# A change to a kernel

A Trainium2 kernel in Tile for eight cores. Each change is traced through the code before it is run; then its result is given, and at the end why.

## The inputs

From the reference program:

~~~python
kernel_name = 'mk_flamingo_gated_d1_seqx_r8_91030b'
~~~

The reference program's inputs, by name, type and shape, before any split over the cores:

~~~text
x: bfloat16 [16, 256, 128]
ctx_512: bfloat16 [16, 1601, 64]
g_xattn: bfloat16 [1]
g_ffn: bfloat16 [1]
L0_xattn_Wk: bfloat16 [128, 128]
L0_xattn_bk: bfloat16 [128]
L0_xattn_Wq: bfloat16 [128, 128]
L0_xattn_bq: bfloat16 [128]
L0_xattn_Wv: bfloat16 [128, 128]
L0_xattn_bv: bfloat16 [128]
L0_xattn_Wck: bfloat16 [64, 128]
L0_xattn_bck: bfloat16 [128]
L0_xattn_Wcq: bfloat16 [128, 128]
L0_xattn_bcq: bfloat16 [128]
L0_xattn_Wcv: bfloat16 [64, 128]
L0_xattn_bcv: bfloat16 [128]
L0_xattn_Wp: bfloat16 [128, 128]
L0_xattn_bp: bfloat16 [128]
L0_ffn_rw1: bfloat16 [128, 512]
L0_ffn_rb1: bfloat16 [512]
L0_ffn_rw2: bfloat16 [512, 8]
L0_ffn_rb2: bfloat16 [8]
L0_ffn_w1: bfloat16 [8, 128, 512]
L0_ffn_b1: bfloat16 [8, 512]
L0_ffn_w2: bfloat16 [8, 512, 128]
L0_ffn_b2: bfloat16 [8, 128]
~~~

## The kernel

This version passes the check below.

~~~python
import contextlib
from collections import deque
import concourse.bass as bass
import concourse.tile as tile
from concourse import mybir
BF = mybir.dt.bfloat16
F32 = mybir.dt.float32
I32 = mybir.dt.int32
ALU = mybir.AluOpType
ACT = mybir.ActivationFunctionType
AX = mybir.AxisListType
PSUM = bass.MemoryType.PSUM
MESH = ("core_a", "core_b", "hbm")
H, D, C, T = 16, 8, 128, 256
NB = 2
UB = 12
LAG = 2
SC = 1.0 / (8.0 ** 0.5)
SAFE = 70.0
def input_shard_spec():
    return {"x": (MESH, None, None), "ctx_512": (MESH, None, None)}
def kernel(tc, ins, outs):
    nc = tc.nc
    out = outs[0]
    V, S, G, PE, SP = nc.vector, nc.scalar, nc.gpsimd, nc.tensor, nc.sync
    with contextlib.ExitStack() as st:
        cp = st.enter_context(tc.tile_pool(name="const", bufs=1))
        wk = st.enter_context(tc.tile_pool(name="work", bufs=2))
        pp = st.enter_context(tc.tile_pool(name="probs", bufs=8))
        hp = st.enter_context(tc.tile_pool(name="hp", bufs=6))
        pa = st.enter_context(tc.tile_pool(name="pa", bufs=1, space=PSUM))
        banks = {nm: pa.tile([128, 512], F32, name=nm) for nm in ("acc", "bg")}
        slots = {"acc": (3, 144), "bg": (1, 512)}
        ps_stack = contextlib.ExitStack()
        ps = ps_stack.enter_context(tc.tile_pool(name="ps", bufs=2, space=PSUM))
        def sc_tile(name):
            return ps.tile([128, UB, 128], F32, name=name, tag="sc")
        def carve(bank, shape, dt, slot=0):
            w = slots[bank][1]
            lo = slot * w
            cols = 1
            for d in shape[1:]:
                cols *= d
            ap = banks[bank][0:shape[0], lo:lo + w]
            if dt != F32:
                ap = ap.bitcast(dt)
            ap = ap[:, 0:cols]
            if len(shape) == 3:
                ap = ap.rearrange("p (a b) -> p a b", b=shape[2])
            elif len(shape) == 4:
                ap = ap.rearrange("p (a b c) -> p a b c", b=shape[2], c=shape[3])
            return ap
        def bg_tile(shape, dt, name):
            return carve("bg", shape, dt)
        def acc_tile(shape, dt, slot):
            return carve("acc", shape, dt, slot)
        x_sb = cp.tile([128, 4, C], BF, name="x_sb")
        x_v = ins["x"][:].rearrange("b s c -> (b s) c").rearrange("(t p) c -> p t c", p=128)
        ctx = [cp.tile([128, 13, 64], BF, name=f"ctx{b}") for b in range(NB)]
        Wckv = cp.tile([128, 2, 256], BF, name="Wckv")
        def load_ctx(b, eng):
            eng.dma_start(out=ctx[b][:, 0:12, :], in_=ins["ctx_512"][b, 0:1536, :].rearrange("(p k) c -> p k c", k=12))
        def load_ctx_tail(b, eng):
            eng.dma_start(out=ctx[b][0:65, 12, :], in_=ins["ctx_512"][b, 1536:1601, :])
        def load_w(nm, eng, rows=128, cols=128):
            t = cp.tile([rows, cols], BF, name="w_" + nm)
            eng.dma_start(out=t[:], in_=ins[nm][:, :])
            return t
        def load_col(nm, eng):
            t = cp.tile([128, 1], BF, name="c_" + nm)
            eng.dma_start(out=t[:], in_=ins[nm][:].unsqueeze(1))
            return t
        SP.dma_start(out=x_sb[:, 0, :], in_=x_v[:, 0, :])
        load_ctx(0, SP)
        warm = cp.tile([128, 1], F32, name="warm")
        V.memset(warm[:], 0.0)
        S.activation(out=warm[:], in_=warm[:], func=ACT.Exp)
        for hf in range(2):
            S.dma_start(out=Wckv[64 * hf:64 * hf + 64, hf, 0:128], in_=ins["L0_xattn_Wck"][:, :])
            V.memset(Wckv[64 - 64 * hf:128 - 64 * hf, hf, :], 0.0)
        Wcq = load_w("L0_xattn_Wcq", SP)
        bck = load_col("L0_xattn_bck", SP)
        bcq = load_col("L0_xattn_bcq", SP)
        load_ctx_tail(0, SP)
        for hf in range(2):
            SP.dma_start(out=Wckv[64 * hf:64 * hf + 64, hf, 128:256], in_=ins["L0_xattn_Wcv"][:, :])
        SP.dma_start(out=x_sb[:, 1:4, :], in_=x_v[:, 1:4, :])
        Wq = load_w("L0_xattn_Wq", SP)
        bq = load_col("L0_xattn_bq", SP)
        Wk = load_w("L0_xattn_Wk", SP)
        bk = load_col("L0_xattn_bk", SP)
        Wv = load_w("L0_xattn_Wv", SP)
        load_ctx(1, SP)
        load_ctx_tail(1, SP)
        Wp = load_w("L0_xattn_Wp", SP)
        bv = load_col("L0_xattn_bv", SP)
        bcv = load_col("L0_xattn_bcv", SP)
        g2 = cp.tile([128, 2], BF, name="g2")
        SP.dma_start(out=g2[:, 0:1], in_=ins["g_xattn"][:].unsqueeze(0).broadcast_to([128, 1]))
        SP.dma_start(out=g2[:, 1:2], in_=ins["g_ffn"][:].unsqueeze(0).broadcast_to([128, 1]))
        bp = cp.tile([1, 128], BF, name="bp")
        SP.dma_start(out=bp[:], in_=ins["L0_xattn_bp"][:].unsqueeze(0))
        rb2 = cp.tile([1, 8], BF, name="rb2")
        SP.dma_start(out=rb2[:], in_=ins["L0_ffn_rb2"][:].unsqueeze(0))
        b2 = cp.tile([8, 128], BF, name="b2")
        SP.dma_start(out=b2[:], in_=ins["L0_ffn_b2"][:, :])
        w1raw = cp.tile([128, 9, 512], BF, name="w1raw")
        w127 = cp.tile([128, 9, 512], BF, name="w127")
        SP.dma_start(out=w1raw[:, 8, :], in_=ins["L0_ffn_rw1"][:, :])
        SP.dma_start(out=w127[:, 8, :], in_=ins["L0_ffn_rw1"][127:128, :].broadcast_to([128, 512]))
        SP.dma_start(out=w1raw[:, 0:8, :], in_=ins["L0_ffn_w1"][:].rearrange("e c h -> c e h"))
        SP.dma_start(out=w127[:, 0:8, :], in_=ins["L0_ffn_w1"][:].rearrange("e c h -> c e h")[127:128].broadcast_to([128, 8, 512]))
        w2 = cp.tile([128, 8, 4, C], BF, name="w2")
        for e in range(8):
            SP.dma_start(out=w2[:, e], in_=ins["L0_ffn_w2"][e].rearrange("(k p) c -> p k c", p=128))
        rw2 = cp.tile([128, 4, 8], BF, name="rw2")
        SP.dma_start(out=rw2[:], in_=ins["L0_ffn_rw2"][:].rearrange("(k p) e -> p k e", p=128))
        hmask = cp.tile([128, H], F32, name="hmask")
        G.memset(hmask[:], 1.0)
        G.affine_select(out=hmask[:], in_=hmask[:], pattern=[[-8, H]], compare_op=ALU.is_ge, fill=0.0, base=0, channel_multiplier=1)
        G.affine_select(out=hmask[:], in_=hmask[:], pattern=[[8, H]], compare_op=ALU.is_ge, fill=0.0, base=7, channel_multiplier=-1)
        hm = cp.tile([128, H, 128], BF, name="hm")
        for h0 in range(0, H, 8):
            S.copy(out=hm[:, h0:h0 + 8, :], in_=hmask[:, h0:h0 + 8].unsqueeze(2).broadcast_to([128, 8, 128]))
        hmb = cp.tile([128, H], BF, name="hmb")
        ident = cp.tile([128, 128], BF, name="ident")
        V.memset(ident[:], 1.0)
        G.affine_select(out=ident[:], in_=ident[:], pattern=[[-1, 128]], compare_op=ALU.is_equal, fill=0.0, base=0, channel_multiplier=1)
        zer = cp.tile([128, 512], BF, name="zer")
        V.memset(zer[:], 0.0)
        ones1 = cp.tile([1, 128], BF, name="ones1")
        G.memset(ones1[:], 1.0)
        twos1 = cp.tile([1, 128], BF, name="twos1")
        G.memset(twos1[:], 2.0)
        v9c = [cp.tile([128, 12, H, 9], BF, name=f"v9c{b}") for b in range(NB)]
        v9s = cp.tile([128, 4, H, 9], BF, name="v9s")
        v9t = [cp.tile([128, 8, 2, 9], BF, name=f"v9t{b}") for b in range(NB)]
        v9l = [cp.tile([16, H, 9], BF, name=f"v9l{b}") for b in range(NB)]
        G.memset(v9c[0][:, :, :, 8:9], 1.0)
        for b in range(NB):
            G.memset(v9t[b][:], 0.0)
            for u in range(2):
                G.memset(v9t[b][64 * u:64 * u + 64, :, u, 8:9], 1.0)
        G.memset(v9s[:, :, :, 8:9], 1.0)
        G.memset(v9c[1][:, :, :, 8:9], 1.0)
        G.tensor_copy(out=hmb[:], in_=hmask[:])
        yfix = cp.tile([128, 4, C], BF, name="yfix")
        G.memset(yfix[:], 0.0)
        fixm = cp.tile([128, C], I32, name="fixm")
        G.memset(fixm[:], 0)
        causal = cp.tile([128, 128], F32, name="causal")
        G.memset(causal[:], 0.0)
        G.affine_select(out=causal[:], in_=causal[:], pattern=[[-1, 128]], compare_op=ALU.is_ge, fill=-1e30, base=0, channel_multiplier=1)
        def ln_parts(src, dst, n, tagp):
            mv = cp.tile([128, n, 2], F32, name=tagp + "mv")
            var = cp.tile([128, n], F32, name=tagp + "var")
            y = cp.tile([128, n], F32, name=tagp + "y")
            tmp = cp.tile([128, n], F32, name=tagp + "tmp")
            sts = cp.tile([128, n, 6], F32, name=tagp + "st")
            def stats():
                for t in range(n):
                    V.bn_stats(out=sts[:, t, :], in_=src(t))
                for t in range(n):
                    V.bn_aggr(out=mv[:, t, :], in_=sts[:, t, :])
            def guess():
                V.tensor_scalar(out=var[:], in0=mv[:, :, 1], scalar1=1e-5, scalar2=None, op0=ALU.add)
                V.tensor_scalar(out=y[:].bitcast(I32), in0=var[:].bitcast(I32), scalar1=1, scalar2=None, op0=ALU.logical_shift_right)
                V.tensor_scalar(out=y[:].bitcast(I32), in0=y[:].bitcast(I32), scalar1=-1, scalar2=0x5F3759DF, op0=ALU.mult, op1=ALU.add)
            def newton():
                V.tensor_mul(out=tmp[:], in0=y[:], in1=y[:])
                V.scalar_tensor_tensor(out=tmp[:], in0=tmp[:], scalar=-0.5, in1=var[:], op0=ALU.mult, op1=ALU.mult)
                V.scalar_tensor_tensor(out=y[:], in0=tmp[:], scalar=1.5, in1=y[:], op0=ALU.add, op1=ALU.mult)
            def norm():
                for t in range(n):
                    V.tensor_scalar(out=dst(t), in0=src(t), scalar1=mv[:, t, 0:1], scalar2=y[:, t:t + 1], op0=ALU.subtract, op1=ALU.mult)
            return [stats, lambda: [guess(), newton()], newton, norm]
        def layer_norm(src, dst, n, tagp):
            for f in ln_parts(src, dst, n, tagp):
                f()
        xn = cp.tile([128, 4, C], BF, name="xn")
        xT = cp.tile([128, 512], BF, name="xT")
        bias_f = {}
        def fcol(nm, col):
            t = cp.tile([128, 1], F32, name="f_" + nm)
            V.tensor_copy(out=t[:], in_=col[:])
            bias_f[nm] = t
        kT = cp.tile([128, 512], BF, name="kT")
        qT = cp.tile([128, 512], BF, name="qT")
        cqT = cp.tile([128, 512], BF, name="cqT")
        cqbd = [cp.tile([128, H, 128], BF, name=f"cqbd{t}") for t in range(4)]
        qbd = [cp.tile([128, H, 128], BF, name=f"qbd{t}") for t in range(4)]
        def transpose_x(t0, n):
            p = bg_tile([128, n * 128], BF, "ptx")
            for t in range(t0, t0 + n):
                PE.transpose(out=p[:, (t - t0) * 128:(t - t0 + 1) * 128], in_=xn[:, t, :], identity=ident[:])
            V.tensor_copy(out=xT[:, t0 * 128:(t0 + n) * 128], in_=p)
        def proj(W, bias, dst, lo, n):
            p = bg_tile([128, 512], F32, "pproj")
            PE.matmul(p[:, 0:n], W[:], xT[:, lo:lo + n], start=True, stop=True)
            V.tensor_scalar(out=dst[:, lo:lo + n], in0=p[:, 0:n], scalar1=bias_f[bias][:], scalar2=None, op0=ALU.add)
        def blockdiag(dst, src, t, h0, n):
            V.tensor_tensor(out=dst[t][:, h0:h0 + n, :], in0=src[:, t * 128:(t + 1) * 128].unsqueeze(1).broadcast_to([128, n, 128]), in1=hm[:, h0:h0 + n, :], op=ALU.mult)
        def vproj():
            p = bg_tile([128, 4, 128], F32, "pv")
            for t in range(4):
                PE.matmul(p[:, t, :], xT[:, t * 128:(t + 1) * 128], Wv[:], start=True, stop=True)
            V.tensor_copy(out=v9s[:, :, :, 0:8], in_=p.rearrange("p t (h d) -> p t h d", d=8))
        cT = [cp.tile([128, 7, 128], BF, name=f"cT{b}") for b in range(NB)]
        ckT = [cp.tile([128, 1601], BF, name=f"ckT{b}") for b in range(NB)]
        klbd = [cp.tile([128, H], BF, name=f"klbd{b}") for b in range(NB)]
        Pm = [cp.tile([16, 256], BF, name=f"Pm{b}") for b in range(NB)]
        def copy(eng, out, in_):
            if eng is S:
                S.copy(out=out, in_=in_)
            else:
                eng.tensor_copy(out=out, in_=in_)
        def ctx_tr(b, pt, eng):
            for m in range(6):
                PE.transpose(out=pt[:, m, :], in_=ctx[b][:, 2 * m:2 * m + 2, :].rearrange("p k c -> p (k c)"), identity=ident[:])
            if b:
                PE.transpose(out=pt[0:64, 6, 0:65], in_=ctx[b][0:65, 12, :], identity=ident[0:65, 0:65])
            copy(eng, cT[b][:, 0:6, :], pt[:, 0:6, :])
            if b:
                copy(eng, cT[b][0:64, 6, 0:65], pt[0:64, 6, 0:65])
        def ctx_k(b, lo, hi, p, eng):
            a = lo
            while a < hi:
                hf, m = divmod(a, 6)
                w = min(4, hi - a, 6 - m)
                PE.matmul(p[:, (a - lo) * 128:(a - lo + w) * 128], Wckv[:, hf, 0:128], cT[b][:, m:m + w, :], start=True, stop=True)
                a += w
            o = ckT[b][:, lo * 128:hi * 128]
            if eng is S:
                S.activation(out=o, in_=p[:, 0:(hi - lo) * 128], func=ACT.Identity, bias=bias_f["bck"][:])
            else:
                V.tensor_scalar(out=o, in0=p[:, 0:(hi - lo) * 128], scalar1=bias_f["bck"][:], scalar2=None, op0=ALU.add)
        def ctx_v(b, j0):
            p = bg_tile([128, 4, 128], F32, "pcv")
            for j in range(j0, j0 + 4):
                hf, m = divmod(j, 6)
                PE.matmul(p[:, j - j0, :], cT[b][:, m, :], Wckv[:, hf, 128:256], start=True, stop=True)
            V.tensor_copy(out=v9c[b][:, j0:j0 + 4, :, 0:8], in_=p.rearrange("p j (h d) -> p j h d", d=8))
        def ctx_tr_tail(b):
            pt = bg_tile([128, 128], BF, "ptt")
            PE.transpose(out=pt[0:64, 0:65], in_=ctx[b][0:65, 12, :], identity=ident[0:65, 0:65])
            V.tensor_copy(out=cT[b][0:64, 6, 0:65], in_=pt[0:64, 0:65])
        def ctx_tail(b):
            cl = wk.tile([64, 16], BF, name="cl", tag="cl")
            V.tensor_copy(out=cl[:], in_=cT[b][0:64, 6, 64:65].broadcast_to([64, 16]))
            p = bg_tile([128, 512], F32, "ptail")
            PE.matmul(p[:, 0:65], Wckv[0:64, 0, 0:128], cT[b][0:64, 6, 0:65], start=True, stop=True)
            for hf in range(2):
                PE.matmul(p[64 * hf:64 * hf + 64, 128:256], cT[b][0:64, 6, 0:64], Wckv[0:64, 0, 128:256], start=True, stop=True)
            PE.matmul(p[0:16, 256:384], cl[:], Wckv[0:64, 0, 128:256], start=True, stop=True)
            V.tensor_scalar(out=ckT[b][:, 1536:1601], in0=p[:, 0:65], scalar1=bias_f["bck"][:], scalar2=None, op0=ALU.add)
            for u in range(2):
                V.tensor_copy(out=v9t[b][64 * u:64 * u + 64, :, u, 0:8], in_=p[64 * u:64 * u + 64, 128 + 64 * u:192 + 64 * u].rearrange("p (h d) -> p h d", d=8))
            V.tensor_tensor(out=v9l[b][:, :, 0:8], in0=p[0:16, 256:384].rearrange("p (h d) -> p h d", d=8), in1=ident[0:16, 0:16].unsqueeze(2).broadcast_to([16, H, 8]), op=ALU.mult)
            V.tensor_copy(out=v9l[b][:, :, 8], in_=ident[0:16, 0:16])
            klf = wk.tile([128, 1], F32, name="klf", tag="klf")
            V.tensor_copy(out=klf[:], in_=ckT[b][:, 1600:1601])
            V.tensor_scalar(out=klbd[b][:], in0=hmask[:], scalar1=klf[:], scalar2=None, op0=ALU.mult)
        def mini(b):
            p = bg_tile([16, 256], F32, "pmini")
            PE.matmul(p[:], klbd[b][:], cqT[:, b * T:(b + 1) * T], start=True, stop=True)
            S.activation(out=Pm[b][:], in_=p[:], func=ACT.Exp, scale=SC)
        cksq = [cp.tile([128, 1601], BF, name=f"cksq{b}") for b in range(NB)]
        sq = cp.tile([128, 3, 512], BF, name="sq")
        mxs = cp.tile([128, 8, H], BF, name="mxs")
        safe = cp.tile([1, 1], I32, name="safe")
        def square_ctx(b):
            G.tensor_mul(out=cksq[b][:], in0=ckT[b][:], in1=ckT[b][:])
        def square_x():
            for i, src in enumerate((kT, cqT, qT)):
                G.tensor_mul(out=sq[:, i, :], in0=src[:], in1=src[:])
        def bound_ctx(b):
            p = bg_tile([128, 13, H], F32, "pbc")
            for j in range(13):
                lo = min(j * 128, 1601 - 128)
                PE.matmul(p[:, j, :], cksq[b][:, lo:lo + 128], hmb[:], start=True, stop=True)
            V.tensor_reduce(out=mxs[:, b, :], in_=p.rearrange("p j h -> p h j"), axis=AX.X, op=ALU.max)
        def bound_x():
            p = bg_tile([128, 12, H], F32, "pbx")
            for i in range(3):
                for t in range(4):
                    PE.matmul(p[:, 4 * i + t, :], sq[:, i, t * 128:(t + 1) * 128], hmb[:], start=True, stop=True)
            V.tensor_reduce(out=mxs[:, 2:8, :], in_=p.rearrange("p (g c) h -> p g h c", c=2), axis=AX.X, op=ALU.max)
        col = cp.tile([128, 1], BF, name="col")
        def bound_col():
            p = bg_tile([128, 128], BF, "pbt")
            PE.transpose(out=p, in_=mxs[:].rearrange("p g h -> p (g h)"), identity=ident[:])
            V.tensor_reduce(out=col[:], in_=p, axis=AX.X, op=ALU.max)
        def bound_flag():
            p = bg_tile([1, 128], F32, "pbr")
            PE.matmul(p, col[:], ident[:], start=True, stop=True)
            row = wk.tile([1, 128], F32, name="brow", tag="brow")
            V.tensor_copy(out=row[:], in_=p)
            pr = wk.tile([1, 64], F32, name="bprod", tag="bprod")
            V.tensor_mul(out=pr[:], in0=row[:, 0:64], in1=row[:, 64:128])
            mx = wk.tile([1, 1], F32, name="bmax", tag="bmax")
            V.tensor_reduce(out=mx[:], in_=pr[:], axis=AX.X, op=ALU.max)
            V.tensor_scalar(out=safe[:], in0=mx[:], scalar1=(SAFE / SC) ** 2, scalar2=None, op0=ALU.is_le)
        def true_max_attention():
            V.memset(fixm[:], 1)
            for b in range(NB):
                v9f = wk.tile([65, H, 9], BF, name="v9f", tag="v9f")
                p = bg_tile([65, 128], F32, "pvf")
                PE.matmul(p, cT[b][0:64, 6, 0:65], Wckv[0:64, 0, 128:256], start=True, stop=True)
                V.tensor_copy(out=v9f[:, :, 0:8], in_=p.rearrange("p (h d) -> p h d", d=8))
                V.memset(v9f[:, :, 8:9], 1.0)
                for t in (2 * b, 2 * b + 1):
                    ys = []
                    for kind in ("s", "c"):
                        nk = 12 if kind == "c" else t % 2 + 1
                        tail = 65 if kind == "c" else 0
                        y = wk.tile([128, H, 8], F32, name="yf" + kind, tag="yf" + kind)
                        for h in range(H):
                            q = (cqbd if kind == "c" else qbd)[t][:, h, :]
                            kk = ckT[b][:, 0:1536] if kind == "c" else kT[:, b * T:b * T + nk * 128]
                            s = ps.tile([128, UB * 128], F32, name="sf", tag="sc")
                            for lo in range(0, nk * 128, 512):
                                hi = min(lo + 512, nk * 128)
                                PE.matmul(s[:, lo:hi], q, kk[:, lo:hi], start=True, stop=True)
                            m = wk.tile([128, 2], F32, name="mf", tag="mf")
                            if kind == "s":
                                sv = wk.tile([128, 256], F32, name="svf", tag="svf")
                                V.tensor_copy(out=sv[:, 0:nk * 128], in_=s[:, 0:nk * 128])
                                V.tensor_add(out=sv[:, nk * 128 - 128:nk * 128], in0=sv[:, nk * 128 - 128:nk * 128], in1=causal[:])
                            else:
                                sv = s
                            V.tensor_reduce(out=m[:, 0:1], in_=sv[:, 0:nk * 128], axis=AX.X, op=ALU.max)
                            if tail:
                                pt = bg_tile([128, 65], F32, "ptf")
                                PE.matmul(pt, q, ckT[b][:, 1536:1601], start=True, stop=True)
                                V.tensor_reduce(out=m[:, 1:2], in_=pt, axis=AX.X, op=ALU.max)
                                V.tensor_max(out=m[:, 0:1], in0=m[:, 0:1], in1=m[:, 1:2])
                            V.tensor_scalar(out=m[:, 0:1], in0=m[:, 0:1], scalar1=-SC, scalar2=None, op0=ALU.mult)
                            P = wk.tile([128, 13 * 128], BF, name="Pf", tag="Pf")
                            S.activation(out=P[:, 0:nk * 128], in_=sv[:, 0:nk * 128], func=ACT.Exp, scale=SC, bias=m[:, 0:1])
                            if tail:
                                S.activation(out=P[:, 1536:1601], in_=pt, func=ACT.Exp, scale=SC, bias=m[:, 0:1])
                            pT = ps.tile([128, 13, 128], BF, name="pTf", tag="sc")
                            for j in range(nk):
                                PE.transpose(out=pT[:, j, :], in_=P[:, j * 128:(j + 1) * 128], identity=ident[:])
                            if tail:
                                PE.transpose(out=pT[0:65, 12, :], in_=P[:, 1536:1601], identity=ident[:])
                            PT = wk.tile([128, 13, 128], BF, name="PTf", tag="PTf")
                            V.tensor_copy(out=PT[:, 0:nk, :], in_=pT[:, 0:nk, :])
                            if tail:
                                V.tensor_copy(out=PT[0:65, 12, :], in_=pT[0:65, 12, :])
                            o = bg_tile([128, 9], F32, "of")
                            for j in range(nk):
                                v = v9c[b][:, j, h, :] if kind == "c" else v9s[:, 2 * b + j, h, :]
                                PE.matmul(o, PT[:, j, :], v, start=(j == 0), stop=(j == nk - 1 and not tail))
                            if tail:
                                PE.matmul(o, PT[0:65, 12, :], v9f[:, h, :], start=False, stop=True)
                            r = wk.tile([128, 1], F32, name="rf", tag="rf")
                            V.reciprocal(out=r[:], in_=o[:, 8:9])
                            V.tensor_scalar(out=y[:, h, :], in0=o[:, 0:8], scalar1=r[:], scalar2=None, op0=ALU.mult)
                        ys.append(y)
                    V.tensor_add(out=yfix[:, t, :], in0=ys[0][:].rearrange("p h d -> p (h d)"), in1=ys[1][:].rearrange("p h d -> p (h d)"))
        tg = cp.tile([128, 2], F32, name="tg")
        def gates():
            S.activation(out=tg[:], in_=g2[:], func=ACT.Tanh)
        w1p = cp.tile([128, 9, 512], BF, name="w1p")
        def prep_w1():
            for e in (8, 0, 1, 2, 3, 4, 5, 6, 7):
                G.tensor_sub(out=w1p[:, e, :], in0=w1raw[:, e, :], in1=w127[:, e, :])
            SP.dma_start(out=w1p[127:128, 8, :], in_=ins["L0_ffn_rb1"][:].unsqueeze(0))
            SP.dma_start(out=w1p[127:128, 0:8, :], in_=ins["L0_ffn_b1"][:, :].unsqueeze(0))
        crow = cp.tile([1, 128], BF, name="crow")
        bs = cp.tile([128, 1], BF, name="bs")
        def prep_small():
            V.tensor_add(out=bs[:], in0=bv[:], in1=bcv[:])
            V.tensor_scalar(out=htf[:], in0=tg[:, 1:2], scalar1=0.5, scalar2=None, op0=ALU.mult)
        def prep_crow():
            p = bg_tile([1, 128], F32, "pcr")
            PE.matmul(p[:], bs[:], Wp[:], start=True, stop=True)
            V.tensor_add(out=crow[:], in0=p[:], in1=bp[:])
        x2 = cp.tile([128, 4, C], F32, name="x2")
        xn2 = cp.tile([128, 4, C], BF, name="xn2")
        x2T = [cp.tile([128, 128], BF, name=f"x2T{t}") for t in range(4)]
        ysc = {}
        def normalise(t, kind, acc):
            rec = wk.tile([128, H], F32, name="rec", tag="rec")
            V.reciprocal(out=rec[:], in_=acc[:, :, 8])
            y = wk.tile([128, H, 8], F32, name="y" + kind, tag="y" + kind)
            V.tensor_mul(out=y[:], in0=acc[:, :, 0:8], in1=rec[:].unsqueeze(2).broadcast_to([128, H, 8]))
            ysc[t, kind] = y
            if t < 3:
                V.memset(acc, 0.0)
        def chain(t):
            st_ = {}
            def a():
                y = wk.tile([128, C], BF, name="yb", tag="yb")
                V.tensor_add(out=y[:], in0=ysc[t, "c"][:].rearrange("p h d -> p (h d)"), in1=ysc[t, "s"][:].rearrange("p h d -> p (h d)"))
                V.copy_predicated(out=y[:], mask=fixm[:], data=yfix[:, t, :])
                st_["y"] = y
            def b():
                pt = bg_tile([128, 128], BF, "pty")
                PE.transpose(out=pt, in_=st_["y"][:], identity=ident[:])
                yT = wk.tile([128, 128], BF, name="yT", tag="yT")
                V.tensor_copy(out=yT[:], in_=pt)
                st_["yT"] = yT
            def c():
                need("crow")
                po = bg_tile([128, 128], F32, "po")
                PE.matmul(po, st_["yT"][:], Wp[:], start=True, stop=False)
                PE.matmul(po, ones1[:], crow[:], start=False, stop=True)
                V.scalar_tensor_tensor(out=x2[:, t, :], in0=po, scalar=tg[:, 0:1], in1=x_sb[:, t, :], op0=ALU.mult, op1=ALU.add)
                lp[0]()
            lp = ln_parts(lambda _: x2[:, t, :], lambda _: xn2[:, t, :], 1, f"ln2{t}")
            def c2():
                lp[1]()
            def c3():
                lp[2]()
                lp[3]()
                V.memset(xn2[:, t, 127:128], 1.0)
            def d():
                p2 = bg_tile([128, 128], BF, "pt2")
                PE.transpose(out=p2, in_=xn2[:, t, :], identity=ident[:])
                V.tensor_copy(out=x2T[t][:], in_=p2)
            return [a, b, c, c2, c3, d]
        out_sb = cp.tile([128, 4, C], BF, name="out_sb")
        oacc = cp.tile([128, 4, C], F32, name="oacc")
        we = cp.tile([128, 4, 8], F32, name="we")
        htf = cp.tile([128, 1], F32, name="htf")
        def router(t, h, half):
            r = {}
            def a():
                pl = bg_tile([128, 8], F32, "pl")
                for k in range(4):
                    PE.matmul(pl, h()[:, k, :], rw2[:, k, :], start=(k == 0), stop=False)
                PE.matmul(pl, ones1[:] if half == 1.0 else twos1[:], rb2[:], start=False, stop=True)
                lg = wk.tile([128, 8], F32, name="lg", tag="lg")
                V.tensor_copy(out=lg[:], in_=pl)
                mx = wk.tile([128, 8], F32, name="mx", tag="mx")
                V.max(out=mx[:], in_=lg[:])
                dd = wk.tile([128, 1], F32, name="dd", tag="dd")
                V.tensor_sub(out=dd[:], in0=mx[:, 0:1], in1=mx[:, 1:2])
                r.update(lg=lg, mx=mx, dd=dd)
            def b():
                th = wk.tile([128, 1], F32, name="th", tag="th")
                S.activation(out=th[:], in_=r["dd"][:], func=ACT.Tanh, scale=0.5 * half)
                thf = wk.tile([128, 1], F32, name="thf", tag="thf")
                V.tensor_scalar(out=thf[:], in0=th[:], scalar1=tg[:, 1:2], scalar2=None, op0=ALU.mult)
                p2f = wk.tile([128, 1], F32, name="p2f", tag="p2f")
                V.tensor_scalar(out=p2f[:], in0=thf[:], scalar1=-0.5, scalar2=htf[:], op0=ALU.mult, op1=ALU.add)
                wa = wk.tile([128, 8], F32, name="wa", tag="wa")
                wb = wk.tile([128, 8], F32, name="wb", tag="wb")
                V.tensor_scalar(out=wa[:], in0=r["lg"][:], scalar1=r["mx"][:, 1:2], scalar2=p2f[:], op0=ALU.is_ge, op1=ALU.mult)
                V.tensor_scalar(out=wb[:], in0=r["lg"][:], scalar1=r["mx"][:, 0:1], scalar2=thf[:], op0=ALU.is_ge, op1=ALU.mult)
                web = wk.tile([128, 8], BF, name="web", tag="web")
                V.tensor_add(out=web[:], in0=wa[:], in1=wb[:])
                V.tensor_add(out=we[:, t, :], in0=wa[:], in1=wb[:])
                r["web"] = web
            def c():
                pw = bg_tile([8, 128], BF, "pw")
                PE.transpose(out=pw, in_=r["web"][:], identity=ident[:])
                weT = wk.tile([8, 128], BF, name="weT", tag="weT")
                V.tensor_copy(out=weT[:], in_=pw)
                r["weT"] = weT
            def d():
                pq = bg_tile([128, 128], F32, "pq")
                PE.matmul(pq, r["weT"][:], b2[:], start=True, stop=True)
                V.tensor_add(out=oacc[:, t, :], in0=pq, in1=x2[:, t, :] if t < 3 else oacc[:, t, :])
            return [a, b, c, d]
        def router_early(t):
            r = {}
            def hidden():
                p = bg_tile([128, 4, 128], F32, "phe")
                for k in range(4):
                    PE.matmul(p[:, k, :], w1p[:, 8, k * 128:(k + 1) * 128], x2T[t][:], start=True, stop=True)
                r["p"] = p
                mid["v"] = True
            def act():
                r["h"] = hp.tile([128, 4, 128], BF, name="hse", tag="hse", bufs=2)
                th = hp.tile([128, 4, 128], BF, name="tht", tag="tht", bufs=2)
                S.activation(out=th[:], in_=r["p"], func=ACT.Tanh, scale=0.5)
                V.scalar_tensor_tensor(out=r["h"][:], in0=th[:], scalar=1.0, in1=r["p"], op0=ALU.add, op1=ALU.mult)
                mid["v"] = False
            ra, rb, rc, rd = router(t, lambda: r["h"], 0.5)
            return [[(hidden, 1), (act, "pre"), (ra, 1), (rb, "pre"), (rc, 1), (rd, 1)]]
        out_v = out[:].rearrange("b s c -> (b s) c").rearrange("(r t p) c -> p r t c", r=8, p=128)
        def gather(t0, n):
            every = cp.tile([128, 8, n * C], BF, name=f"every{t0}")
            with tc.collective(replica_groups=[list(range(8))], shared_outs=[every[:]], sems=1) as cc:
                (recv,) = cc.sems
                cc.remote_dma_broadcast_einops(every[:], out_sb[:, t0:t0 + n, :].rearrange("p t c -> p (t c)"), remote_sem=recv, repeat="R p f -> S p R f")
                cc.wait_inc(recv, 16, acquire=[every[:]])
            for t in range(n):
                SP.dma_start(out=out_v[:, :, t0 + t, :], in_=every[:, :, t * C:(t + 1) * C])
        bgq = deque()
        cur = deque()
        side = deque()
        done = set()
        clock = {"side": 0}
        mid = {"v": False}
        def add(fn, *args, label=None, w=1):
            bgq.append([(fn, args, label, w)])
        def add_group(fns):
            bgq.append([(f, (), None, w) for f, w in fns])
        def peek():
            if not cur and bgq:
                cur.extend(bgq.popleft())
            return cur[0][3] if cur else None
        def step():
            if peek() is None:
                return 1
            fn, args, label, w = cur.popleft()
            fn(*args)
            if label:
                done.add(label)
            return w
        def pump_pre():
            if peek() == "pre":
                step()
                return True
            return False
        def pump():
            clock["side"] += 1
            if "guard" in done and side and (clock["side"] >= 2 or not (cur or bgq)) and not mid["v"]:
                clock["side"] = 0
                f = side.popleft()
                f()
                return
            for _ in range(2):
                if peek() == "pre" or step():
                    break
        def flush():
            while cur or bgq or side:
                if side and not mid["v"]:
                    f = side.popleft()
                    f()
                step()
        def need(label):
            while label not in done:
                step()
        def keep_warm(n, src):
            for _ in range(n):
                PE.matmul(banks["acc"][:], zer[:, 0:128], src, start=True, stop=True, skip_group_check=True)
        ms = contextlib.ExitStack()
        ms.enter_context(tc.manual_schedule(engines={mybir.EngineType.PE, mybir.EngineType.Activation, mybir.EngineType.DVE}))
        keep_warm(6, zer[:])
        layer_norm(lambda _: x_sb[:, 0, :], lambda _: xn[:, 0, :], 1, "ln1a")
        pt0 = ps.tile([128, 6, 128], BF, name="pt0", tag="sc")
        for m in range(6):
            PE.transpose(out=pt0[:, m, :], in_=ctx[0][:, 2 * m:2 * m + 2, :].rearrange("p k c -> p (k c)"), identity=ident[:])
        S.copy(out=cT[0][:, 0:2, :], in_=pt0[:, 0:2, :])
        S.copy(out=cT[0][:, 2:6, :], in_=pt0[:, 2:6, :])
        keep_warm(1, ctx[0][:, 0:8, :])
        fcol("bck", bck)
        transpose_x(0, 1)
        pk0 = ps.tile([128, 768], F32, name="pk0", tag="sc")
        ctx_k(0, 0, 2, pk0, S)
        fcol("bcq", bcq)
        proj(Wcq, "bcq", cqT, 0, 128)
        PE.matmul(pk0[:, 512:768], Wckv[:, 0, 0:128], cT[0][:, 4:6, :], start=True, stop=True)
        PE.matmul(pk0[:, 256:512], Wckv[:, 0, 0:128], cT[0][:, 2:4, :], start=True, stop=True)
        S.activation(out=ckT[0][:, 256:768], in_=pk0[:, 256:768], func=ACT.Identity, bias=bias_f["bck"][:])
        keep_warm(3, cT[0][:, 0:4, :])
        for h0 in range(0, 16, 4):
            blockdiag(cqbd, cqT, 0, h0, 4)
        def bgk():
            return bg_tile([128, 512], F32, "pkh")
        lp = ln_parts(lambda t: x_sb[:, 1 + t, :], lambda t: xn[:, 1 + t, :], 3, "ln1b")
        add(ctx_v, 0, 0, label="cv0_0")
        add(lp[0], w=0)
        add(lambda: ctx_k(0, 6, 10, bgk(), V), label="ck0_6")
        add(lp[1], w=0)
        add(ctx_v, 0, 4, label="cv0_4")
        add(lp[2], w=0)
        add(lambda: ctx_k(0, 10, 12, bgk(), V), label="ck0_10")
        add(lp[3], w=0)
        add(ctx_v, 0, 8, label="cv0_8")
        add(ctx_tr_tail, 0)
        add(transpose_x, 1, 3)
        add(ctx_tail, 0)
        add(proj, Wcq, "bcq", cqT, 128, 384, label="tail0")
        add(lambda: [fcol("bq", bq), fcol("bk", bk)], w=0)
        add(proj, Wk, "bk", kT, 0, 512)
        add(proj, Wq, "bq", qT, 0, 512)
        add(vproj)
        add(mini, 0, label="mini0")
        for h0 in range(0, 16, 8):
            add(blockdiag, qbd, qT, 0, h0, 8, label="self0" if h0 else None, w=0)
        for h0 in range(0, 16, 8):
            add(blockdiag, qbd, qT, 1, h0, 8, label="self1" if h0 else None, w=0)
        for h0 in range(0, 16, 8):
            add(blockdiag, cqbd, cqT, 1, h0, 8, label="cross1" if h0 else None, w=0)
        add(lambda: [square_ctx(0), square_x()], w=0)
        add(gates, w="pre")
        add(lambda: ctx_tr(1, bg_tile([128, 7, 128], BF, "ptb"), V))
        add(prep_small, w=0)
        add(lambda: ctx_k(1, 0, 4, bgk(), V))
        add(prep_crow, label="crow")
        add(lambda: ctx_k(1, 4, 8, bgk(), V))
        add(lambda: ctx_k(1, 8, 12, bgk(), V))
        add(ctx_tail, 1, label="tail1")
        add(square_ctx, 1, w=0)
        add(bound_ctx, 0)
        add(bound_x)
        add(ctx_v, 1, 0)
        add(bound_ctx, 1)
        add(ctx_v, 1, 4)
        add(bound_col)
        add(ctx_v, 1, 8)
        add(bound_flag, label="flag")
        add(mini, 1, label="mini1")
        for t in (2, 3):
            for nm, dst, src in (("self", qbd, qT), ("cross", cqbd, cqT)):
                for h0 in range(0, 16, 8):
                    add(blockdiag, dst, src, t, h0, 8, label=f"{nm}{t}" if h0 else None, w=0)
        add(prep_w1, w=0)
        done.add("cross0")
        blocks = []
        for t in range(4):
            sl = ([(t, "s0", 0, h) for h in range(H)] if t % 2 else []) + [(t, "sd", 0, h) for h in range(H)]
            cl = [(t, "c", j, h) for j in range(12) for h in range(H)] + [(t, "x", 0, h) for h in range(8)]
            blocks += cl + sl if t == 0 else sl + cl
        left = {}
        for t, kind, j, h in blocks:
            k = (t, "s" if kind[0] == "s" else "c")
            left[k] = left.get(k, 0) + 1
        accs = {}
        def get_acc(t, k):
            if (t, k) not in accs:
                acc = acc_tile([128, H, 9], F32, 0 if k == "c" else (1 if t else 2))
                accs[t, k] = acc
            return accs[t, k]
        def scores(unit):
            s = sc_tile("s")
            i = 0
            while i < len(unit):
                t, kind, j, h = unit[i]
                b = t // 2
                n = 1
                while i + n < len(unit) and (i + n) % 4 and unit[i + n] == (t, kind, j, h + n):
                    n += 1
                if kind == "c":
                    need(f"cross{t}")
                    if b == 0 and j >= 6:
                        need("ck0_6" if j < 10 else "ck0_10")
                    PE.matmul(s[:, i:i + n, :], ckT[b][:, j * 128:j * 128 + 128], cqbd[t][:, h:h + n, :], start=True, stop=True)
                elif kind == "x":
                    need(f"tail{b}")
                    for u in range(2):
                        PE.matmul(s[64 * u:64 * u + 64, i:i + n, :], ckT[b][:, 1536:1600], cqbd[t][:, 8 * u + h:8 * u + h + n, :], start=True, stop=True)
                else:
                    need(f"self{t}")
                    k0 = b * T if kind == "s0" else t * 128
                    PE.matmul(s[:, i:i + n, :], kT[:, k0:k0 + 128], qbd[t][:, h:h + n, :], start=True, stop=True)
                i += n
            return s
        def mask(unit, P):
            i = 0
            while i < len(unit):
                n = 1
                if unit[i][1] == "sd":
                    while i + n < len(unit) and unit[i + n][1] == "sd":
                        n += 1
                    G.affine_select(out=P[:, i:i + n, :], in_=P[:, i:i + n, :], pattern=[[0, n], [1, 128]], compare_op=ALU.is_ge, fill=0.0, base=0, channel_multiplier=-1)
                i += n
        def pvs(unit, P):
            ended = []
            for i, (t, kind, j, h) in enumerate(unit):
                b = t // 2
                k = "s" if kind[0] == "s" else "c"
                acc = get_acc(t, k)
                if kind == "c":
                    if b == 0:
                        need(f"cv0_{j // 4 * 4}")
                    PE.matmul(acc[:, h, :], P[:, i, :], v9c[b][:, j, h, :], start=False, stop=False, skip_group_check=True)
                elif kind == "x":
                    if h == 0:
                        need(f"mini{b}")
                        PE.matmul(acc.rearrange("p h d -> p (h d)"), Pm[b][:, (t % 2) * 128:(t % 2) * 128 + 128], v9l[b][:].rearrange("p h d -> p (h d)"), start=False, stop=False, skip_group_check=True)
                    PE.matmul(acc.rearrange("p (u h) d -> p u h d", u=2)[:, :, h, :], P[:, i, :], v9t[b][:, h], start=False, stop=False, skip_group_check=True)
                else:
                    kt = 2 * b if kind == "s0" else t
                    PE.matmul(acc[:, h, :], P[:, i, :], v9s[:, kt, h, :], start=False, stop=False, skip_group_check=True)
                left[t, k] -= 1
                if left[t, k] == 0:
                    ended.append((t, k, acc))
            for t, k, acc in ended:
                normalise(t, k, acc)
                if left[t, "c"] == 0 and left[t, "s"] == 0 and t < 3:
                    cs = chain(t)
                    side.extend(cs)
                    side.append(lambda t=t: [add_group(g) for g in router_early(t)])
        units = [blocks[i:i + UB] for i in range(0, len(blocks), UB)]
        pend = deque()
        for ui, unit in enumerate(units):
            if "flag" in done and "guard" not in done:
                ok = nc.values_load(safe[0:1, 0:1], min_val=0, max_val=1)
                with tc.If(ok == 0, preferred_fallthrough_block=False):
                    true_max_attention()
                done.add("guard")
                print("guard before unit", ui)
            s = scores(unit)
            n = len(unit)
            P = pp.tile([128, UB, 128], BF, name="P", tag="P")
            pre = pump_pre()
            S.activation(out=P[:, 0:n, :], in_=s[:, 0:n, :], func=ACT.Exp, scale=SC)
            mask(unit, P)
            pend.append((unit, P))
            if len(pend) > (5 if ui < 8 else LAG):
                pvs(*pend.popleft())
                if len(pend) > LAG:
                    pvs(*pend.popleft())
            if not pre:
                pump()
        flush()
        while pend:
            for _ in range(4):
                PE.matmul(banks["bg"][:], zer[:, 0:128], zer[:], start=True, stop=True, skip_group_check=True)
            pvs(*pend.popleft())
        ps_stack.close()
        fh = st.enter_context(tc.tile_pool(name="fh", bufs=2, space=PSUM))
        fo = st.enter_context(tc.tile_pool(name="fo", bufs=2, space=PSUM))
        hid = {}
        pbank = {}
        seq = [(t, e) for t in range(2) for e in range(8)] + [(2, 0), (2, 1), (3, 8)]
        seq += [(2, e) for e in range(2, 8)] + [(3, e) for e in range(8)]
        steps = chain(3)
        r3 = router(3, lambda: hid[3, 8], 1.0)
        at = {0: [steps[0]], 1: [steps[1]], 2: [steps[2]], 3: [steps[3]], 4: [steps[4]], 7: [steps[5]], 11: [r3[0]], 14: [r3[2]], 15: [r3[3]]}
        opair = {"po": None, "held": []}
        def expert_out(t, e):
            if not opair["held"]:
                opair["po"] = fo.tile([128, 2, C], F32, name="poe", tag="poe")
            i = len(opair["held"])
            opair["held"].append((t, e))
            for k in range(4):
                PE.matmul(opair["po"][:, i, :], hid[t, e][:, k, :], w2[:, e, k, :], start=(k == 0), stop=(k == 3))
        def drain_pair():
            for i, (t, e) in enumerate(opair["held"]):
                dst = oacc if e < 7 else out_sb
                V.scalar_tensor_tensor(out=dst[:, t, :], in0=opair["po"][:, i, :], scalar=we[:, t, e:e + 1], in1=(x2 if (t, e) == (3, 0) else oacc)[:, t, :], op0=ALU.mult, op1=ALU.add)
            opair["held"] = []
        outq = deque()
        pairs = [seq[i:i + 2] for i in range(0, len(seq), 2)]
        n = len(pairs)
        for i in range(n + 2):
            if i < n:
                items = pairs[i]
                p = fh.tile([128, 8, 128], F32, name="ph", tag="ph")
                for a, (t, e) in enumerate(items):
                    for k in range(4):
                        PE.matmul(p[:, 4 * a + k, :], w1p[:, e, k * 128:(k + 1) * 128], x2T[t][:], start=True, stop=True)
                h = hp.tile([128, 8, 128], BF, name="hT", tag="hT")
                m = 4 * len(items)
                if i == 12:
                    r3[1]()
                S.activation(out=h[:, 0:m, :], in_=p[:, 0:m, :], func=ACT.Silu)
                for a, (t, e) in enumerate(items):
                    hid[t, e] = h[:, 4 * a:4 * a + 4, :]
                outq.append(items)
            for f in at.get(i, []):
                f()
            if i >= 2:
                items = [it for it in outq.popleft() if it[1] < 8]
                for t, e in items:
                    expert_out(t, e)
                drain_pair()
                for t, e in items:
                    if e == 7 and t:
                        gather(*{1: (0, 2), 2: (2, 1), 3: (3, 1)}[t])
        ms.close()
~~~

## The check

Each version is built for the chip and then run in the instruction-level simulator with its race detector on. The run must end, and the outputs must be finite and agree with the reference within bounds. A version can fail by a data race, a semaphore race, a deadlock, NaN or inf, wrong values, a read of memory that it has not written, or a refusal by the build. The simulator fills memory that was never written with NaN and refuses most reads of bytes that still belong to an earlier tile. Tile gives a tile its slot at its first write; tiles of one tag take their slots in the order in which the code first writes them, while other ready work may be reordered; a deadlock over slots is found when the kernel is built.

## Change 1, to the kernel above

~~~diff
--- before.py
+++ after.py
@@ -299,7 +299,7 @@
             V.tensor_mul(out=pr[:], in0=row[:, 0:64], in1=row[:, 64:128])
             mx = wk.tile([1, 1], F32, name="bmax", tag="bmax")
             V.tensor_reduce(out=mx[:], in_=pr[:], axis=AX.X, op=ALU.max)
-            V.tensor_scalar(out=safe[:], in0=mx[:], scalar1=(SAFE / SC) ** 2, scalar2=None, op0=ALU.is_le)
+            V.tensor_scalar(out=safe[:], in0=mx[:], scalar1=-1.0, scalar2=None, op0=ALU.is_le)
         def true_max_attention():
             V.memset(fixm[:], 1)
             for b in range(NB):
~~~

### Trace

1. The diff has one hunk. In `bound_flag`, `scalar1` of the last `V.tensor_scalar` goes from `(SAFE / SC) ** 2` to `-1.0`, with `op0=ALU.is_le` kept. It touches `safe` [1,1] I32 and its input `mx` [1,1] F32. No shape, tag, bank or semaphore line changes.

2. Is the instruction still legal? It has one SBUF input, one fp32 immediate and an I32 output, as before. The Trainium skill's page "VectorE: DVE Perf Modes" calls a constant operand an fp32 instruction immediate. -1.0 fits, so this closes.

3. What value does `safe` take? `square_ctx` and `square_x` form products of a value with itself. The `hmb` entries are 0 or 1. `bound_ctx` and `bound_x` sum such squares and take maxima, `bound_col` takes a further max, and `bound_flag` multiplies two of these maxima. Every value is at least 0, so `mx <= -1.0` is false and `safe` is 0 on every input.

4. What follows from 0? `ok = nc.values_load(safe[0:1, 0:1], min_val=0, max_val=1)` gives 0, which is in range. `tc.If(ok == 0, ...)` is taken, and `true_max_attention` now executes. It executes at its place in the code, so its operands have to be ready there.

5. Where is the guard? `pump` makes up to two steps and stops after one with nonzero weight. First trips: unit 0 does `cv0_0`; unit 1 `lp[0]` and `ck0_6`; unit 2 `lp[1]` and `cv0_4`; unit 3 `lp[2]` and `ck0_10`; unit 4 `lp[3]` and `cv0_8`; units 5 to 8 the tail transpose, `transpose_x`, `ctx_tail` and the 384-column cq projection. Unit 9 does `fcol` and kT, 10 qT, 11 `vproj`, 12 `mini0`. Units 13 to 15 do two blockdiag steps each, and unit 16 does the squares. Unit 17 takes `gates` through `pump_pre`.

6. Continuing: unit 18 `ctx_tr(1)`, 19 `prep_small` and ck, 20 `crow`, 21 and 22 ck, 23 `tail1`, 24 the square and `bound_ctx(0)`, 25 `bound_x`, 26 `ctx_v`, 27 `bound_ctx(1)`, 28 `ctx_v`, 29 `bound_col`, 30 `ctx_v`, 31 `bound_flag`. The guard is therefore traced before unit 32. `side` cannot displace a step earlier, since it needs "guard" in `done`.

7. Do `need` calls pull later steps forward? Blocks number 216 for t=0 and 232 for t=1, so t=2 starts at block 448, inside unit 37 (blocks 444 to 455). `need("self2")` first occurs there. At the guard, `mini 1` and all eight blockdiag calls for t=2 and t=3 are still in `bgq`.

8. What does the fallback read? For b=0, t=0 and t=1: `qbd[0]`, `qbd[1]`, `cqbd[0]`, `cqbd[1]`, `kT`, `ckT[0]`, `cT[0]`, `v9c[0]` and `v9s`, all written by then. For b=1, `ckT[1]`, `cT[1]` and `v9c[1]` are complete, since `ctx_v 1, 8` ran at unit 30. `q = (cqbd if kind == "c" else qbd)[t][:, h, :]` for t=2 begins with kind "s", which reads `qbd[2][:, 0, :]`. Its only writer is `blockdiag(qbd, qT, 2, 0, 8)`, still queued. The same holds for `qbd[3]`, `cqbd[2]` and `cqbd[3]`.

9. Could reordering put those writes first? They are DVE instructions traced after the guard under `manual_schedule`, and the If is a discrete unit. Nothing orders them before it. The tiles are in `const`, one buffer each under their own names, so no earlier data is there; the simulator's fill is NaN.

10. Following the value: t=2, h=0 puts NaN into `s` through the matmul. `sv`, `m`, `P`, `PT` and `o` carry it, and `yfix[:, 2, :]` receives it. `fixm` is 1, so `copy_predicated` in chain `a` replaces a finite `y` with it, and it goes on to `x2` and the outputs.

11. Other places in the fallback: `sf` takes 1536 fp32, three banks, and `pTf` takes 3328 bytes under the same tag. The first write of a row's `o` group uses `start=True`. For t=0 and t=1 the algebra matches the ordinary path, value biases being added in `crow`. No earlier fault appears.

12. Weighing: the forced branch reaches query tiles for rows 2 and 3 before any writer, on every schedule. The forecast is NaN on the way. A report naming the unwritten read itself is the near alternative.

Verdict before the run: it produces NaN or inf (chance of passing: 6 in 100).

### Result

The version read memory that it had not written, or went out of bounds.

~~~text
concourse.bass_interp.WorkerFailure: Worker process crashed during simulation: 1 (exit code 1), 2 (exit code 1), 3 (exit code 1), 4 (exit code 1), 5 (exit code 1), 6 (exit code 1), 7 (exit code 1), 8 (exit code 1)
Worker 1 raised RuntimeError: Attempt to read data for sbuf tensor qbd2_235 (id: 58) accessed memory that's uninitialized
(The other workers' errors are in this exception's `raised`, and on stderr.)
~~~

## Trying a fix

Step 8 found this: the message's `qbd2_235` is `qbd[2]`, read uninitialised on workers 1 to 8 because its `blockdiag` is still in `bgq` at the guard. A repair is to trace all blockdiag calls through `cross3` before the If; `mini 1` comes along in queue order.

~~~diff
--- before.py
+++ after.py
@@ -693,4 +693,5 @@
         for ui, unit in enumerate(units):
             if "flag" in done and "guard" not in done:
+                need("cross3")
                 ok = nc.values_load(safe[0:1, 0:1], min_val=0, max_val=1)
                 with tc.If(ok == 0, preferred_fallthrough_block=False):
~~~

`need("cross3")` steps through `mini 1` and the eight blockdiag calls of rows 2 and 3, so `qbd` and `cqbd` are complete before the branch. Their inputs `qT`, `cqT`, `hm` and `klbd[1]` are already written, and no held `bg` tile is overwritten. The branch for rows 2 and 3 now runs to its end for the first time, so a wrong value or an ordering fault there could still show; its algebra reads as correct. Chance of passing: 88 in 100.

The patched version passed the check.

The pass confirms the cure: `safe` is 0 on every input, so the forced branch ran and the outputs agreed; it was not run on a chip. "read uninitialised on workers 1 to 8" goes too far: the printed read is worker 1's, and the others show only exit code 1. The cost is that the eight calls no longer spread over later units, and `mini 1`, which the branch does not read, comes along. By the code, queueing the calls before `bound_flag` would also put the writers before the branch; that was not run.

## Why change 1 failed

The deciding rule comes from the check: a read of memory that the version has not written can fail it, whatever the value would have done later. In the first passing kernel the order was the same; there the threshold `(SAFE / SC) ** 2` evidently kept the branch untaken on the test's inputs. A chip would be harmed: by the code, whatever the unwritten query tile holds goes through `yfix` and `copy_predicated` into the outputs.

The trace in hindsight. Step 12's "The forecast is NaN on the way" is false, since the simulator refused the read itself; the step did name that report as "the near alternative". Steps 3 to 8 decided it, and recounted they hold. Step 10 is false in "t=2, h=0 puts NaN into `s` through the matmul": the run stopped at the read, before any such value. The failing run compared no output, so it left step 11's view of the rest of the fallback open. The patched version keeps `scalar1=-1.0` and passed with the branch taken, which bears that view out on the test's inputs. No second fault showed.

To carry over. When a change forces a rarely taken branch, find where the branch is traced in the deferred-work queue and check that each tile it reads has its writer before that point. An operand with no writer there can be reported as an unwritten read before any NaN spreads.
